# A change to a kernel

A Trainium2 kernel in raw Bass. Each change is traced through the code before it is run; then its result is given, and at the end why.

## The inputs

From the reference program:

~~~python
kernel_name = 'mk_flamingo_gated_d2_seqx_r8_927d6c'
~~~

The reference program's inputs, by name, type and shape:

~~~text
x: float32 [2, 512, 128]
ctx_1024: float32 [2, 154, 128]
g_xattn: float32 [2]
g_ffn: float32 [2]
L0_xattn_Wq: float32 [128, 1024]
L0_xattn_Wk: float32 [128, 1024]
L0_xattn_Wv: float32 [128, 1024]
L0_xattn_Wo: float32 [1024, 128]
L0_xattn_bo: float32 [128]
L0_xattn_q_gamma: float32 [64]
L0_xattn_q_beta: float32 [64]
L0_xattn_k_gamma: float32 [64]
L0_xattn_k_beta: float32 [64]
L0_ffn_w_router: float32 [8, 128]
L0_ffn_w_gate: float32 [256, 128]
L0_ffn_w_down: float32 [8, 128, 256]
L1_xattn_fm_w: float32 [8, 8]
L1_xattn_fm_b: float32 [8]
L1_xattn_fc_w: float32 [128, 256]
L1_xattn_fc_b: float32 [128]
L1_ffn_Wr: float32 [128, 8]
L1_ffn_br: float32 [8]
L1_ffn_W1: float32 [8, 128, 512]
L1_ffn_b1: float32 [8, 512]
L1_ffn_W2: float32 [8, 512, 128]
L1_ffn_b2: float32 [8, 128]
~~~

## The kernel

This version passes the check below. Parts that the changes do not touch are left out, as marked.

~~~python
from contextlib import ExitStack
import numpy as np
import concourse.bass as bass
from concourse import mybir
ALU = mybir.AluOpType
ACT = mybir.ActivationFunctionType
AX = mybir.AxisListType
F32 = mybir.dt.float32
F16 = mybir.dt.float16
BF16 = mybir.dt.bfloat16
U32 = mybir.dt.uint32
P = 128
B, N, D = 2, 512, 128
M = 154
KA, KC, KCP = 128, 26, 32
KW = KA + KCP
TB = N // P
T = B * TB
NH, HD = 16, 64
G = 4
NG = NH // G
GT = B * NG
EPS = 1e-5
# ... lines 24 to 26 left out
FD = 16
NB = (N * B + E1 * (P - 1)) // P
WS = 64.0
ROW = {}
# ... lines 31 to 35 left out
ROWS = _at
def build(nc, x_d, out_d, rows_d, ident_d, tri_d, ctx_d, wq_d, wk_d, wv_d, wo_d, fm_d,
          wgate_d, wdown_d, wrouter_d, fcw_d, wr_d, w1_d, b1_d, w2_d, b2_d):
    with ExitStack() as ctx:
        def sb(name, shape, dt=F32):
            return ctx.enter_context(nc.sbuf_tensor(name, shape, dt))
        def sem(name):
            return ctx.enter_context(nc.semaphore(name))
# ... lines 44 to 46 left out
        e32 = sb("e32", [P, G + 1, N])
        eh = sb("eh", [P, 2, G + 1, N], F16)
        el = sb("el", [P, 2, G + 1, N], F16)
        e_flat = e32[:].rearrange("p a b -> p (a b)")
        eh_flat = eh[:].rearrange("p z a b -> p (z a b)").bitcast(F32)
# ... lines 52 to 60 left out
        def row(name):
            a, b = ROW[name]
            return rows[:, a:b]
        ident16 = sb("ident16", [P, P], F16)
        identb = sb("identb", [P, P], BF16)
        big = sb("big", [P, 5 * 2048 + T * NH * P], F16)
        wsp = big[:, 0:5 * 2048].rearrange("p (i v n) -> p i v n", i=5, v=2)
        c16 = sb("c16", [P, 2, 2 * B * P], F16)
        th = sb("th", [P, 4])
        hmean = sb("hmean", [P, 2, NH])
# ... lines 71 to 79 left out
        km = work[:, 0:4096].rearrange("p (c h a d) -> p c h a d", c=2, h=NH, a=2)
        kT = sb("kT", [P, 2, B, NH, KW], F16)
        qn = work[:, 6144:8192].rearrange("p (z h d) -> p z h d", z=2, h=NH)
        qs = big[:, 5 * 2048:].rearrange("p (t h a d) -> p t h a d", t=T, h=NH, a=2)
        qT = sb("qT", [P, 3, G, N], F16)
        va = sb("va", [P, 2, B, NH, HD + 1], F16)
        vc = sb("vc", [P, 2, B, NH, HD + 1], F16)
        mx = sb("mx", [P, 2, TB, G])
        m12 = sb("m12", [P, 2, TB, 2, G], BF16)
        mT = sb("mT", [2 * G, 2, N], BF16)
        kf = e_flat[:, 0:2 * G * KW].rearrange("p (z h k) -> p z h k", z=2, h=G)
# ... lines 91 to 97 left out
        onesb = sb("onesb", [P, P], BF16)
        wgs = sb("wgs", [P, 2, F0], F16)
        fcs = sb("fcs", [P, 2, 2 * D], F16)
        gt = sb("gt", [P, 8, T, 8])
        g1 = sb("g1", [P, 4, T])
# ... lines 103 to 109 left out
        hs = work[:, 0:2048].rearrange("p (c n) -> p c n", c=2)
        hh0 = work[:, 2048:4096].bitcast(F16).rearrange("p (c v n) -> p c v n", c=2, v=2)
        yw = work[:, 4096:6144].rearrange("p (z e d) -> p z e d", z=2, e=E0)
        fk = stage[:, 4096:5120].rearrange("p (c h d) -> p c h d", c=2 * B, h=NH)
# ... lines 114 to 122 left out
        va1, vc1 = (v[:].rearrange("p v b h d -> p (v b h d)")[:, 0:B * NH * 3 * V1].bitcast(BF16)
                    .rearrange("p (b h a d) -> p b h a d", b=B, h=NH, a=3) for v in (va, vc))
        fms = sb("fms", [P, 2, D], F16)
        osum1 = work[:, 0:T * NH * 3 * V1].rearrange("p (t h d) -> p t h d", t=T, h=NH)
        os1 = stage[:, 0:T * NH * V1].rearrange("p (t h d) -> p t h d", t=T, h=NH)
# ... lines 128 to 146 left out
        xs_d = nc.dram_tensor("sorted_tokens", (NB * P, D), F32, kind="Internal").ap()
        ys_d = nc.dram_tensor("sorted_outputs", (NB * P, D), F32, kind="Internal").ap()
        ps = ctx.enter_context(nc.psum_tensor("ps", [P, 8, 512], F32))
# ... lines 150 to 245 left out
        def per_layer(name):
            return [sem(f"{name}{k}") for k in range(2)]
        s_qt = per_layer("queries_transposed")
        s_qea = per_layer("queries_out_act")
        s_qed = per_layer("queries_out_dve")
        s_s1 = per_layer("scores_for_max")
        s_mx = per_layer("maxima")
        s_ms = per_layer("maxima_split")
        s_mt = per_layer("maxima_transposed")
        s_md = per_layer("maxima_in_stacks")
        s_me = per_layer("maxima_out")
        s_s2 = per_layer("scores_a")
        s_s2c = per_layer("scores_c")
        s_e = per_layer("exps_a")
        s_ec = per_layer("exps_c")
        s_eha = per_layer("exps_hi_act")
        s_ehp = per_layer("exps_hi_pool")
        s_el = per_layer("exps_lo")
        s_pv = per_layer("weighted_values")
        s_pve = per_layer("weighted_values_out")
        s_on = sem("heads_normalised")
        s_ot = sem("heads_transposed")
# ... lines 268 to 273 left out
        s_bo = sem("bias_added")
        s_x = sem("residual_updated")
        JOBS = (("kv", 0), ("kv", 1), ("q", 0), ("q", 1), ("q", 2), ("q", 3), ("kv", 2), ("kv", 3),
                ("q", 4), ("q", 5), ("q", 6), ("q", 7))
        NJ = len(JOBS)
        KTJOB = (3, 4, 5, 6, 9, 10, 11, 12)
        PROJ = []
        for _n in range(NJ):
            kind, i = JOBS[_n]
            PROJ.append(("k" if kind == "kv" else "q", i))
            if _n and JOBS[_n - 1][0] == "kv":
                PROJ.append(("km", JOBS[_n - 1][1]))
            if kind == "kv":
                PROJ.append(("v", i))
        def job_of(what, i):
            return JOBS.index(("q" if what == "q" else "kv", i))
        def pair(n):
            b = 2 * (n % 3)
            return ps[:, b:b + 2, :]
        def pair_of(what, i):
            return pair(PROJ.index((what, i)))
        kT1 = kT[:].bitcast(BF16)
        q_stack = (qs.rearrange("p t h a d -> p t h (a d)"), qs1.rearrange("p t h a d -> p t h (a d)"))
        q_T = (qT[:], qT[:].bitcast(BF16))
        ident_q = (ident16, identb)
        QK = (P, 6 * FD)
        SCALE = (1.0, D ** -0.5)
        KPARTS = ((kT[:, 0], kT[:, 1]), (kT1[:, 0],))
        QM = (P - 1, 6 * FD)
        SK = (P, P)
        VW = (HD + 1, 3 * (FD + 1))
        osums = (osum, osum1)
        def pv_parts(k, b, h, c):
            if k == 0:
                v = vc if c else va
                return ((0, v[:, 0, b, h, :]), (0, v[:, 1, b, h, :]), (1, v[:, 0, b, h, :]))
            v = (vc1 if c else va1)[:, b, h].rearrange("p a d -> p (a d)")
            return ((0, v), (1, v[:, 0:2 * V1]))
        def groups():
            return range(-2, GT + 1)
        def where(g, j):
            return G * g + j, g // NG, G * (g % NG) + j
        MROWS = (1, 2)
        m_T = (mT[:].bitcast(F16), mT[:])
        m_1 = (m12[:].bitcast(F16), m12[:])
        def attention_pe(pe, k):
            qTk = q_T[k]
            def scores_for_max(g, j):
                i, b, h = where(g, j)
                if j == 0:
                    pe.wait_ge(s_qea[k], g + 1)
                if j == 2:
                    pe.wait_ge(s_qed[k], g + 1)
                for half in range(2):
                    if i:
                        pe.wait_ge(s_mx[k], 2 * (i - 1) + half + 1)
                    for u in range(2):
                        t = 2 * half + u
                        last = pe.matmul(ps[:, half, u * M:u * M + M], qTk[0:QK[k], g % 3, j, t * P:t * P + P],
                                         KPARTS[k][0][0:QK[k], b, h, 0:M], start=True, stop=True)
                    last.then_inc(s_s1[k], 1)
            def scores(g, j):
                i, b, h = where(g, j)
                if j == 0:
                    pe.wait_ge(s_md[k], 16 * MROWS[k] * (g + 1))
                if i >= 2:
                    pe.wait_ge(s_e[k], i - 1)
                n = len(KPARTS[k])
                for q, kk in enumerate(KPARTS[k]):
                    last = pe.matmul(ps[:, 2 + i % 2, :], kk[0:SK[k], b, h, 0:KA], qTk[0:SK[k], g % 3, j, :],
                                     start=(q == 0), stop=(q == n - 1))
                last.then_inc(s_s2[k], 1)
            def scores_c(g):
                if g:
                    pe.wait_ge(s_ec[k], g)
                n = len(KPARTS[k])
                for q, kk in enumerate(KPARTS[k]):
                    for j in range(G):
                        i, b, h = where(g, j)
                        last = pe.matmul(ps[KCP * j:KCP * j + KCP, 4, :], kk[0:SK[k], b, h, KA:KW],
                                         qTk[0:SK[k], g % 3, j, :], start=(q == 0), stop=(q == n - 1),
                                         tile_position=(0, KCP * j))
                last.then_inc(s_s2c[k], 1)
            def stacks_ready(b):
                if k == 0:
                    pe.wait_ge(s_ql, TB * (b + 1))
                    pe.wait_ge(s_kl, NG * (b + 1))
                else:
                    pe.wait_ge(s_qd, 3 * (b + 1))
                    pe.wait_ge(s_qa, 2 * (b + 1))
                    pe.wait_ge(s_qp, b + 1)
            def queries_in(g, half):
                if g % NG == 0 and half == 0:
                    stacks_ready(g // NG)
                if half:
                    pe.wait_ge(s_qea[k], g + 1)
                elif g:
                    pe.wait_ge(s_me[k], g)
                o = ps[:, 5, :].bitcast(BF16 if k else F16)
                for u in range(2):
                    h = G * (g % NG) + 2 * half + u
                    for t in range(TB):
                        last = pe.transpose(o[0:QK[k], u * N + t * P:u * N + t * P + P],
                                            q_stack[k][:, TB * (g // NG) + t, h, :], ident_q[k][:])
                last.then_inc(s_qt[k], 1)
            def times_values(g, j):
                i, b, h = where(g, j)
                if j == 0:
                    pe.wait_ge(s_el[k], (G + 1) * (g + 1))
                if i >= 2:
                    pe.wait_ge(s_pve[k], i - 1)
                for t in range(TB):
                    out = ps[:, 6 + i % 2, t * VW[k]:(t + 1) * VW[k]]
                    prods = []
                    for c, (slot, lo, hi) in enumerate(((j, 0, KA), (G, KCP * j, KCP * j + KC))):
                        for part, v in pv_parts(k, b, h, c):
                            prods.append(((eh, el)[part][lo:hi, g % 2, slot, t * P:t * P + P], v[lo:hi]))
                    for n, (w, v) in enumerate(prods):
                        last = pe.matmul(out[:, 0:v.shape[1]], w, v, start=(n == 0), stop=(n == len(prods) - 1))
                last.then_inc(s_pv[k], 1)
            def maxima_in(g):
                pe.wait_ge(s_ms[k], g + 1)
                pe.wait_ge(s_qed[k], g + 1)
                o = ps[:, 5, :].bitcast(BF16 if k else F16)
                for t in range(TB):
                    last = pe.transpose(o[0:MROWS[k] * G, t * P:t * P + P],
                                        m_1[k][:, g % 2, t, 0:MROWS[k]].rearrange("p a j -> p (a j)"), ident_q[k][:])
                last.then_inc(s_mt[k], 1)
            for it in groups():
                ahead, now, behind = 0 <= it + 1 < GT, 0 <= it < GT, 0 <= it - 1 < GT
                if ahead:
                    scores_for_max(it + 1, 1)
                if now:
                    scores(it, 0)
                if ahead:
                    scores_for_max(it + 1, 2)
                if now:
                    scores(it, 1)
                if ahead:
                    scores_for_max(it + 1, 3)
                if behind:
                    times_values(it - 1, 0)
                if now:
                    scores(it, 2)
                if ahead:
                    maxima_in(it + 1)
                if now:
                    scores_c(it)
                    scores(it, 3)
                if behind:
                    times_values(it - 1, 1)
                if it + 2 < GT:
                    queries_in(it + 2, 0)
                if behind:
                    times_values(it - 1, 2)
                if it + 2 < GT:
                    queries_in(it + 2, 1)
                    scores_for_max(it + 2, 0)
                if behind:
                    times_values(it - 1, 3)
        def queries_out(eng, k, g, half):
            o = ps[:, 5, :].bitcast(BF16 if k else F16)[0:QK[k], :].rearrange("p (u n) -> p u n", u=2)
            dst = q_T[k][0:QK[k], g % 3, 2 * half:2 * half + 2, :]
            eng.wait_ge(s_qt[k], 2 * g + half + 1)
            if half == 0:
                eng.activation(dst, o, ACT.Copy).then_inc(s_qea[k], 1)
            else:
                eng.tensor_copy(dst, o).then_inc(s_qed[k], 1)
        def maxima_to_stacks(sp, k, g):
            sp.wait_ge(s_me[k], g + 1)
            for a in range(MROWS[k]):
                sp.dma_start(q_T[k][QM[k] + a:QM[k] + a + 1, g % 3, :, :],
                             m_T[k][G * a:G * a + G, g % 2, :]).then_inc(s_md[k], 16)
        ORDER = (0, 1, 2, G, 3)
        def e32_free(eng, k, g, j):
            if g:
                eng.wait_ge(s_el[k], (G + 1) * (g - 1) + ORDER.index(j) + 1)
        def attention_act(act, k, beside=None):
            def exps(g, j):
                if k == 0 and g == 0 and j == 0:
                    act.wait_ge(s_kl, GT)
                i = G * g + j
                act.wait_ge(s_s2[k], i + 1)
                e32_free(act, k, g, j)
                act.activation(e32[:, j, :], ps[:, 2 + i % 2, :], ACT.Exp, scale=SCALE[k]).then_inc(s_e[k], 1)
            def exps_c(g):
                act.wait_ge(s_s2c[k], g + 1)
                e32_free(act, k, g, G)
                act.activation(e32[:, G, :], ps[:, 4, :], ACT.Exp, scale=SCALE[k]).then_inc(s_ec[k], 1)
            def values_out(g, j):
                i, b, h = where(g, j)
                act.wait_ge(s_pv[k], i + 1)
                act.activation(osums[k][:, TB * b:TB * b + TB, h, :],
                               ps[:, 6 + i % 2, 0:TB * VW[k]].rearrange("p (t d) -> p t d", t=TB),
                               ACT.Copy).then_inc(s_pve[k], 1)
            for it in groups():
                ahead, now, behind = 0 <= it + 1 < GT, 0 <= it < GT, 0 <= it - 1 < GT
                if now:
                    exps(it, 0)
                    exps(it, 1)
                    act.wait_ge(s_e[k], G * it + 1)
                    if it >= 2:
                        act.wait_ge(s_pv[k], G * (it - 1))
                    act.activation(eh[:, it % 2, 0, :], e32[:, 0, :], ACT.Copy).then_inc(s_eha[k], 1)
                if behind:
                    values_out(it - 1, 0)
                if now:
                    exps(it, 2)
                if ahead:
                    act.wait_ge(s_mt[k], it + 2)
                    if it >= 1:
                        act.wait_ge(s_md[k], 16 * MROWS[k] * it)
                    act.activation(m_T[k][0:MROWS[k] * G, (it + 1) % 2, :],
                                   ps[0:MROWS[k] * G, 5, :].bitcast(BF16 if k else F16)[:, 0:N],
                                   ACT.Copy).then_inc(s_me[k], 1)
                if now:
                    exps_c(it)
                    exps(it, 3)
                if it + 2 < GT:
                    queries_out(act, k, it + 2, 0)
                if behind:
                    values_out(it - 1, 1)
                if behind:
                    values_out(it - 1, 2)
                    values_out(it - 1, 3)
                if now and beside:
                    beside(it)
        def attention_pool(pool, k, beside=None):
            for g in range(GT):
                for j in ORDER[1:]:
                    if j == G:
                        pool.wait_ge(s_ec[k], g + 1)
                    else:
                        pool.wait_ge(s_e[k], G * g + j + 1)
                    if g >= 2:
                        pool.wait_ge(s_pv[k], G * (g - 1))
                    pool.tensor_scalar(eh[:, g % 2, j, :], e32[:, j, :], 1.0, 0.0, ALU.mult, ALU.add)\
                        .then_inc(s_ehp[k], 1)
                if beside:
                    beside(g)
        def attention_dve(dve, k, link):
            def lo(g):
                for n, j in enumerate(ORDER):
                    if n == 0:
                        dve.wait_ge(s_eha[k], g + 1)
                        if g >= 2:
                            dve.wait_ge(s_pv[k], G * (g - 1))
                    else:
                        dve.wait_ge(s_ehp[k], G * g + n)
                    dve.tensor_tensor(el[:, g % 2, j, :], e32[:, j, :], eh[:, g % 2, j, :], ALU.subtract)\
                       .then_inc(s_el[k], 1)
            def maxima(g, heads):
                for j in heads:
                    i = G * g + j
                    for half in range(2):
                        dve.wait_ge(s_s1[k], 2 * i + half + 1)
                        dve.tensor_reduce(mx[:, g % 2, 2 * half:2 * half + 2, j],
                                          ps[:, half, 0:2 * M].rearrange("p (u m) -> p u m", u=2),
                                          AX.X, ALU.max).then_inc(s_mx[k], 1)
            def maxima_split(g):
                dve.wait_ge(s_mx[k], 2 * G * (g + 1))
                if g >= 2:
                    dve.wait_ge(s_mt[k], g - 1)
                hi = m_1[k][:, g % 2, :, 0, :]
                if k == 0:
                    dve.tensor_copy(hi, mx[:, g % 2]).then_inc(s_ms[k], 1)
                else:
                    link(dve.tensor_copy(hi, mx[:, g % 2]))
                    dve.tensor_tensor(m_1[k][:, g % 2, :, 1, :], mx[:, g % 2], hi, ALU.subtract).then_inc(s_ms[k], 1)
            for it in groups():
                if 0 <= it + 1 < GT:
                    maxima(it + 1, range(1, G))
                    maxima_split(it + 1)
                if 0 <= it < GT:
                    lo(it)
                if it + 2 < GT:
                    maxima(it + 2, (0,))
                    queries_out(dve, k, it + 2, 1)
        on = qs_flat[:, 8192:12288].bitcast(F32)\
            .rearrange("p (z n) -> p z n", z=2)
        HCH = (NH * HD // P, NH * FD // P)
        oT = qs_flat[:, 12288:16384].rearrange("p (z l n) -> p z l n", z=2, l=2)
        def project_out_pe(pe, k, weights):
            C = HCH[k]
            for t in range(T + 1):
                if t < T:
                    if t % 2:
                        pe.wait_ge(s_onp, 4 * k + t // 2 + 1)
                    else:
                        pe.wait_ge(s_on, 4 * k + t // 2 + 1)
                    if t >= 2:
# ... lines 565 to 580 left out
        def project_out_act(act, k):
            C = HCH[k]
            for t in range(T):
                act.wait_ge(s_ot, T * k + t + 1)
                if t >= 2:
                    act.wait_ge(s_wo, T * k + t - 1)
                act.activation(oT[:, t % 2, 0, 0:C * P], ps[:, 2 * (t % 2):2 * (t % 2) + 2, :]
                               .rearrange("p a b -> p (a b)")[:, 0:C * P], ACT.Copy).then_inc(s_oh, 1)
        def normalised(eng, k, o, r, t):
            C, W = HCH[k], o.shape[3]
            if t >= 2:
                eng.wait_ge(s_ot, T * k + t - 1)
            return eng.tensor_tensor(on[:, t % 2, 0:C * P].rearrange("p (h d) -> p h d", d=W), o[:, t],
                                     r[:, t, :].unsqueeze(2).to_broadcast([P, NH, W]), ALU.mult)
        def project_out_pool(pool, k, o, r):
            pool.wait_ge(s_rs, k + 1)
            for t in range(1, T, 2):
                normalised(pool, k, o, r, t).then_inc(s_onp, 1)
        def project_out_dve(dve, k, o, r, midway):
            C = HCH[k]
# ... lines 601 to 613 left out
        def ln_pe(pe, k):
            for t in range(T):
                pe.wait_ge(s_xn, T * k + t + 1)
                pe.transpose(ps[:, 6 + t // 4, (t % 4) * P:(t % 4 + 1) * P], xn[:, t, :], ident[:]).then_inc(s_xt, 1)
        def halves(ap):
            return (ap[:, 0:N], ap[:, N:2 * N])
        def ln_act(act, k):
            for u in range(2):
                act.wait_ge(s_xt, T * k + TB * (u + 1))
                if k in (1, 3):
                    act.activation(halves(xnT)[u], ps[:, 6 + u, :], ACT.Copy).then_inc(s_xf, 1)
                if k < 3:
                    act.activation(halves(xh[:, 0, :])[u], ps[:, 6 + u, :], ACT.Copy).then_inc(s_xhi, 1)
        def ln_dve(dve, k):
            for u in range(2):
                dve.wait_ge(s_xhi, 2 * k + u + 1)
                dve.tensor_tensor(halves(xh[:, 1, :])[u], ps[:, 6 + u, :], halves(xh[:, 0, :])[u],
                                  ALU.subtract).then_inc(s_xlo, 1)
        def router_pe(pe, k):
            pe.wait_ge(s_xf, 2 * k + 2)
            pe.wait_ge(dma["small"], 5 * 16)
            for t in range(T):
                last = pe.matmul(ps[:, 5, t * 8:t * 8 + 8], xnT[:, t * P:t * P + P], wrt[:, k, :], start=True, stop=True)
            last.then_inc(s_rt, 1)
        DVE_TILES = (3, 5, 7)
        def x0_count(t):
            return sum(u not in DVE_TILES for u in range(t + 1))
        LG, EX, GA, MA, MB, KM, CO, TM = range(8)
        def wide(ap):
            return ap.unsqueeze(2).to_broadcast([P, T, 8])
        def iota():
            return rows[:, ROW["iota"][0]:ROW["iota"][1]].unsqueeze(1).to_broadcast([P, T, 8])
# ... lines 646 to 672 left out
        def gates_act(act, k):
            act.wait_ge(s_gm, k + 1)
            act.activation(gt[:, EX], gt[:, LG], ACT.Exp).then_inc(s_ge, 1)
        block = ctx.enter_context(nc.Block())
        @block.sync
        def _(sp):
# ... lines 679 to 693 left out
            sp.dma_start(fcf.rearrange("p (c d) -> p c d", d=D), fcw_d).then_inc(dma["fcw"], 16)
            for g in range(GT):
                maxima_to_stacks(sp, 0, g)
            sp.wait_ge(s_zqb, 1)
# ... lines 698 to 700 left out
            for e in range(E1):
                if e >= 2:
                    for g in range(3) if e == 2 else (e,):
                        maxima_to_stacks(sp, 1, g)
                    sp.wait_ge(s_wl, 2 * (e - 1))
# ... lines 706 to 708 left out
            for q in range(2):
                b0, b1 = 8 * q, min(8 * q + 8, NB)
                sp.dma_start(xs_rows[:, b0:b1, :], xs_d[b0 * P:b1 * P].rearrange("(b p) d -> p b d", p=P))\
                  .then_inc(s_xl[q], 16)
            for q in range(4):
                b0, b1 = 4 * q, min(4 * q + 4, NB)
                sp.wait_ge(s_ye, b1)
                sp.dma_start(ys_d[b0 * P:b1 * P].rearrange("(b p) d -> p b d", p=P), ys_rows[:, b0:b1, :])\
                  .then_inc(s_ys, 16)
            for u in range(2):
                sp.wait_ge(s_x, 6 + u)
                sp.dma_start(out_d.rearrange("(t p) d -> p t d", p=P)[:, TB * u:TB * u + TB],
                             x[:, TB * u:TB * u + TB]).then_inc(s_fin, 16)
            sp.wait_ge(s_fin, 32)
        def heads(ap):
            return ap.rearrange("p (h d) -> p h d", d=HD)
        def bc(ap, shape, axis):
            return ap.unsqueeze(axis).to_broadcast(shape)
        @block.vector
        def _(dve):
            links = [0]
            reciprocals = [0]
            def link(ins, to=None):
                if to is not None:
                    reciprocals[0] += 1
                    ins.then_inc(to, 1)
                    dve.wait_ge(to, reciprocals[0])
                    return
                links[0] += 1
                ins.then_inc(s_dve, 1)
                dve.wait_ge(s_dve, links[0])
            def rsqrt_newton(y, v, t):
                link(dve.tensor_tensor(t, y, y, ALU.mult))
                link(dve.scalar_tensor_tensor(out=t, in0=t, scalar=-0.5, in1=v, op0=ALU.mult, op1=ALU.mult))
                return dve.scalar_tensor_tensor(out=y, in0=t, scalar=1.5, in1=y, op0=ALU.add, op1=ALU.mult)
            def residual(k, u):
                dve.wait_ge(s_wo, T * k + TB * (u + 1))
                dve.wait_ge(s_bo, 2 * k + 2)
                xs = x[:, TB * u:TB * u + TB, :]
                dve.scalar_tensor_tensor(out=xs, in0=ps[:, 4 + u, :].rearrange("p (t d) -> p t d", t=TB),
                                         scalar=th[:, k:k + 1], in1=xs, op0=ALU.mult, op1=ALU.add).then_inc(s_x, 1)
                dve.wait_ge(s_x, 2 * k + u + 1)
                statistics_of(range(TB * u, TB * u + TB))
            def statistics_of(tiles, by_tile=False):
                for t in tiles:
                    if by_tile and t not in DVE_TILES:
                        dve.wait_ge(s_x0, x0_count(t))
                    i = dve.bn_stats(st[:, t, :], x[:, t, :])
                link(i)
                for t in tiles:
                    i = dve.bn_aggr(mv[:, t, :], st[:, t, :])
                if tiles[-1] == T - 1:
                    i.then_inc(s_mv, 1)
            def layernorm(k):
                dve.wait_ge(s_mv, k + 1)
                dve.tensor_scalar(lnv[:, 0, :], mv[:, :, 1], 1.0, EPS, ALU.mult, ALU.add).then_inc(s_lv, 1)
                dve.wait_ge(s_ly, k + 1)
                link(rsqrt_newton(lnv[:, 1, :], lnv[:, 0, :], lnv[:, 2, :]))
                for t in range(T):
                    dve.tensor_scalar(xn[:, t, :], x[:, t, :], mv[:, t, 0:1], lnv[:, 1, t:t + 1],
                                      ALU.subtract, ALU.mult).then_inc(s_xn, 1)
            def minus_means(w, i):
                link(dve.tensor_reduce(hmean[:, i, :], heads(w), AX.X, ALU.add, negate=True))
                return dve.tensor_scalar(hmean[:, i, :], hmean[:, i, :], 1.0 / HD, None, ALU.mult)
            def split_lo(w, k):
                dve.tensor_tensor(wsp[:, k, 1, :], w, wsp[:, k, 0, :], ALU.subtract).then_inc(s_wlo, 1)
# ... lines 775 to 780 left out
            L = HD - 1
# ... lines 782 to 804 left out
            def statistics(n):
                kind, i = JOBS[n]
                dst = ssk[:, 0, i, :] if kind == "kv" else ssq[:, 0, i, :]
                for half in range(2):
                    dve.wait_ge(s_sqr, 2 * n + half + 1)
                    hs = slice(half * NH // 2, (half + 1) * NH // 2)
                    last = dve.tensor_reduce(dst[:, hs], heads(sq[:, n % 2, :])[:, hs, :], AX.X, ALU.add)
                link(last)
                dve.tensor_scalar(dst, dst, 1.0 / HD, EPS, ALU.mult, ALU.add).then_inc(s_ss, 1)
            def normalised(n):
                kind, i = JOBS[n]
                dve.wait_ge(s_ry, n + 1)
                if kind == "kv":
# ... lines 818 to 820 left out
                    for half in range(2):
                        hs = slice(half * NH // 2, (half + 1) * NH // 2)
                        dve.wait_ge(s_proj, 2 * PROJ.index(("km", i)) + half + 1)
                        dve.tensor_tensor(km[:, i % 2, hs, 0, :], heads(pair_of("km", i)[:, half, :]),
                                          bc(ssk[:, 1, i, hs], [P, NH // 2, HD], 2), ALU.mult).then_inc(s_km, 1)
                else:
                    link(rsqrt_newton(ssq[:, 1, i, :], ssq[:, 0, i, :], ssq[:, 2, i, :]))
                    if i >= 2:
# ... lines 829 to 834 left out
            for n in range(NJ + 2):
# ... lines 836 to 844 left out
                if n < NJ and JOBS[n][0] == "kv":
                    c = JOBS[n][1]
                    dve.wait_ge(s_vh, c + 1)
                    v = vc if c % 2 else va
                    pv = pair_of("v", c).rearrange("p a (h d) -> p (a h) d", d=HD)
                    dve.tensor_tensor(v[:, 1, c // 2, :, 0:HD], pv, v[:, 0, c // 2, :, 0:HD],
# ... lines 851 to 855 left out
            attention_dve(dve, 0, link)
            dve.wait_ge(s_pve[0], B * NH)
            link(dve.reciprocal(rsum[:], osum[:, :, :, HD]), s_rs)
            project_out_dve(dve, 0, osum[:, :, :, 0:HD], rsum, lambda: residual(0, 0))
# ... lines 860 to 862 left out
            def hidden_lo(c):
                dve.wait_ge(s_h0, c + 1)
                dve.tensor_tensor(hh0[:, c, 1, :], hs[:, c, :], hh0[:, c, 0, :], ALU.subtract).then_inc(s_l0, 1)
# ... lines 866 to 877 left out
            for t in range(T):
# ... lines 879 to 900 left out
                if t == 3:
# ... lines 902 to 904 left out
                    for c in range(2 * B):
                        v = (vc1 if c % 2 else va1)[:, c // 2]
                        for part, slot in enumerate((0, 1, 4)):
                            last = dve.tensor_copy(v[:, :, part, 0:FD], ks[:, c, :, slot, :])
                    last.then_inc(s_kd, 1)
# ... lines 910 to 916 left out
            for b in range(B):
                ts = slice(TB * b, TB * b + TB)
                dve.wait_ge(s_qa, 2 * b + 1)
                link(dve.tensor_tensor(rq[:, ts], fq[:, ts], qs1[:, ts, :, 0, :], ALU.subtract))
# ... lines 921 to 924 left out
            attention_dve(dve, 1, link)
            dve.wait_ge(s_os, GT - 2)
            for g in (GT - 2, GT - 1):
                i, b, h = where(g, 0)
                dve.wait_ge(s_pve[1], G * (g + 1))
                for t in range(TB * b, TB * b + TB):
                    last = dve.tensor_reduce(os1[:, t, h:h + G], osum1[:, t, h:h + G].rearrange("p h (a d) -> p h d a", a=3),
                                             AX.X, ALU.add)
# ... lines 933 to 941 left out
            NBL, FIRST, BASE, END = range(4)
            def w8(ap, axis):
                return ap.unsqueeze(axis).to_broadcast([P, 8, 8])
            link(dve.tensor_tensor(e88[:], w8(total, 2), w8(row("k128"), 1), ALU.is_gt))
            link(dve.tensor_reduce(e8[:, NBL], e88[:], AX.X, ALU.add))
            link(dve.tensor_tensor(e88[:], w8(e8[:, NBL], 1), row("before").rearrange("p (a b) -> p a b", a=8), ALU.mult))
# ... lines 948 to 956 left out
            link(dve.tensor_reduce(bexp[:, 0], boh[:], AX.X, ALU.add))
            link(dve.tensor_scalar(bexp[:, 1], bexp[:, 0], float(E1 - 1), None, ALU.min))
            dve.tensor_copy(bexp_i[:], bexp[0:1, 1]).then_inc(s_be, 1)
            link(dve.tensor_tensor(boh[:], row("iota").unsqueeze(1).to_broadcast([P, NB, E1]),
# ... lines 961 to 973 left out
            for q in range(4):
                b0, b1 = 4 * q, min(4 * q + 4, NB)
                dve.wait_ge(s_bh, q + 1)
                dve.tensor_tensor(xsT[:, 1, b0 * P:b1 * P], ps[:, 6 + q % 2, 0:(b1 - b0) * P], xsT[:, 0, b0 * P:b1 * P],
# ... lines 978 to 983 left out
            for u in range(2):
                dve.wait_ge(s_yg[u], 16 * TB)
                dve.wait_ge(s_x, 5)
                xu = x[:, TB * u:TB * u + TB, :]
                dve.scalar_tensor_tensor(out=xu, in0=y_tok[:, TB * u:TB * u + TB, :], scalar=th[:, 3:4], in1=xu,
                                         op0=ALU.mult, op1=ALU.add).then_inc(s_x, 1)
        @block.gpsimd
        def _(pool):
# ... lines 992 to 997 left out
            def cast(dst, src):
                return pool.tensor_scalar(dst, src, 1.0, 0.0, ALU.mult, ALU.add)
# ... lines 1000 to 1050 left out
            def link(ins):
                links[0] += 1
                ins.then_inc(s_pool, 1)
                pool.wait_ge(s_pool, links[0])
            pool.wait_ge(dma["wgate"], 16)
            pool.wait_ge(dma["wdown"], 16)
            pool.wait_ge(s_qt[0], 2 * GT)
            wd_hi, wd_lo = (wds[:, w].rearrange("p c n -> p (c n)") for w in range(2))
            for w, hi, lo in ((wgf, wgs[:, 0, :], wgs[:, 1, :]), (wdf, wd_hi, wd_lo)):
# ... lines 1060 to 1084 left out
            for b in range(B):
                ts = slice(TB * b, TB * b + TB)
                pool.wait_ge(s_fq, 2 * b + 2)
                cast(qs1[:, ts, :, 1, :], fq[:, ts]).then_inc(s_qp, 1)
            def weights_lo(e):
                pool.wait_ge(s_wh, e + 1)
                for v in range(2):
                    pool.tensor_tensor(w1s[:, e, 1, 512 * v:512 * v + 512], w1f[:, e % 2, v, :],
                                       w1s[:, e, 0, 512 * v:512 * v + 512], ALU.subtract).then_inc(s_wl, 1)
            def parts_summed(g):
                i, b, h = where(g, 0)
                pool.wait_ge(s_pve[1], G * (g + 1))
                o3 = osum1[:, TB * b:TB * b + TB, h:h + G]
                o1 = os1[:, TB * b:TB * b + TB, h:h + G]
                link(pool.tensor_tensor(o1, o3[:, :, :, 0:V1], o3[:, :, :, V1:2 * V1], ALU.add))
                pool.tensor_tensor(o1, o1, o3[:, :, :, 2 * V1:3 * V1], ALU.add).then_inc(s_os, 1)
            def beside(g):
                if g >= 2:
                    parts_summed(g - 2)
                if g < GT - 1:
                    weights_lo(g)
            attention_pool(pool, 1, beside)
# ... lines 1107 to 1119 left out
            for t in range(T):
                pool.indirect_dma_start(out=y_tok[:, t, :], out_offset=None, in_=ys_d,
                                        in_offset=bass.IndirectOffsetOnAxis(ap=slots_i[:, t:t + 1], axis=0))\
                    .then_inc(s_yg[t // TB], 16)
        @block.scalar
        def _(act):
            links = [0]
            def link(ins):
                links[0] += 1
                ins.then_inc(s_act, 1)
                act.wait_ge(s_act, links[0])
            def rsqrt_first(y, v):
                link(act.activation(y, v, ACT.Ln))
                return act.activation(y, y, ACT.Exp, scale=-0.5)
# ... lines 1134 to 1137 left out
            act.wait_ge(dma["ctx"], 16)
            act.activation(c16[:, 0, :], ctxT.rearrange("p a b -> p (a b)"), ACT.Copy).then_inc(s_chi, 1)
            act.wait_ge(s_wc, 1)
            act.activation(wsp[:, 1, 0, :], wk, ACT.Copy).then_inc(s_whi, 1)
            act.wait_ge(dma["wv"], 16)
            act.activation(wsp[:, 3, 0, :], wv, ACT.Copy).then_inc(s_whi, 1)
            act.wait_ge(s_wkm, 2)
            act.activation(wsp[:, 2, 0, :], wkm, ACT.Copy).then_inc(s_whi, 1)
            for n in range(NJ + 2):
                if n < NJ:
                    kind, i = JOBS[n]
                    what = "k" if kind == "kv" else "q"
                    if n >= 2:
                        act.wait_ge(s_ss, n - 1)
# ... lines 1152 to 1155 left out
                if 0 <= n - 1 < NJ:
                    kind, i = JOBS[n - 1]
                    act.wait_ge(s_ss, n)
                    st_ = ssk if kind == "kv" else ssq
                    rsqrt_first(st_[:, 1, i, :], st_[:, 0, i, :]).then_inc(s_ry, 1)
                if n < NJ and JOBS[n][0] == "kv":
                    c = JOBS[n][1]
                    act.wait_ge(s_proj, 2 * (PROJ.index(("v", c)) + 1))
                    v = vc if c % 2 else va
                    pv = pair_of("v", c).rearrange("p a (h d) -> p (a h) d", d=HD)
                    act.activation(v[:, 0, c // 2, :, 0:HD], pv, ACT.Copy).then_inc(s_vh, 1)
                if n == 0:
                    act.wait_ge(s_wc, 2)
                    act.activation(wsp[:, 0, 0, :], wq, ACT.Copy).then_inc(s_whi, 1)
                    act.wait_ge(s_lv, 1)
                    rsqrt_first(lnv[:, 1, :], lnv[:, 0, :]).then_inc(s_ly, 1)
                if n == 1:
                    ln_act(act, 0)
                if 0 <= n - 2 < NJ and JOBS[n - 2][0] == "q":
                    t = JOBS[n - 2][1]
                    act.wait_ge(s_qn, 2 * (t + 1))
                    act.activation(qs[:, t, :, 0, 0:HD - 1], qn[:, t % 2, :, 0:HD - 1], ACT.Copy).then_inc(s_qh, 1)
                if n in KTJOB:
                    g = KTJOB.index(n)
# ... lines 1180 to 1187 left out
                    if g == 0:
                        act.wait_ge(s_zs, 16)
                    act.activation(kT[:, 0, b, h:h + G, :], kf[:, g % 2, :, :], ACT.Copy).then_inc(s_kh, 1)
                if n == NJ - 2:
                    act.wait_ge(dma["wo"], 16)
                    act.activation(wsp[:, 4, 0, :], wo, ACT.Copy).then_inc(s_whi, 1)
            attention_act(act, 0)
            project_out_act(act, 0)
            def layernorm(k):
                act.wait_ge(s_lv, k + 1)
                rsqrt_first(lnv[:, 1, :], lnv[:, 0, :]).then_inc(s_ly, 1)
                ln_act(act, k)
            layernorm(1)
            act.preload_act_table(ACT.Silu)
            for c in range(2):
# ... lines 1203 to 1205 left out
                act.wait_ge(s_hs, c + 1)
                act.activation(hh0[:, c, 0, :], hs[:, c, :], ACT.Copy).then_inc(s_h0, 1)
            act.preload_act_table_set("natural_log_exp_and_others")
            gates_act(act, 0)
# ... lines 1210 to 1213 left out
            for slot in (0, 2, 5):
                act.activation(ks[:, :, :, slot, :], fk, ACT.Copy).then_inc(s_ka, 1)
            act.wait_ge(s_kd, 1)
            for slot in (1, 3):
                act.activation(ks[:, :, :, slot, :], rk, ACT.Copy).then_inc(s_ka, 1)
            for g in range(GT):
                act.wait_ge(s_k1, g + 1)
                b, h = g // NG, G * (g % NG)
                act.activation(kT1[0:6 * FD, 0, b, h:h + G, :],
                               ps[:, 6 + g % 2, :].bitcast(BF16)[0:6 * FD, 0:G * KW].rearrange("p (h k) -> p h k", h=G),
                               ACT.Copy).then_inc(s_k1e, 1)
            act.wait_ge(s_k1, GT)
            act.activation(qT[QM[1]:P].bitcast(F32).rearrange("p z j n -> p (z j n)").rearrange("p (a n) -> p a n", n=P),
                           ident[QM[1]:P].unsqueeze(1).to_broadcast([P - QM[1], 3 * G * N // 2 // P, P]),
                           ACT.Copy, scale=0.0).then_inc(s_m1, 1)
            layernorm(2)
            act.wait_ge(s_zqb, 1)
            for b in range(B):
                ts = slice(TB * b, TB * b + TB)
                act.activation(fq[:, ts, :, 0:8], zq[:, ts], ACT.Exp).then_inc(s_fq, 1)
                act.activation(fq[:, ts, :, 8:16], zq[:, ts], ACT.Exp, scale=-1.0).then_inc(s_fq, 1)
                act.wait_ge(s_fq, 2 * b + 2)
                act.activation(qs1[:, ts, :, 0, :], fq[:, ts], ACT.Copy).then_inc(s_qa, 1)
                act.activation(qs1[:, ts, :, 4, :], fq[:, ts], ACT.Copy).then_inc(s_qa, 1)
            def weights_hi(e):
                act.wait_ge(dma_e[e % 2], 32 * (e // 2 + 1))
                act.activation(w1s[:, e, 0, :], w1f[:, e % 2].rearrange("p v n -> p (v n)"), ACT.Copy).then_inc(s_wh, 1)
            attention_act(act, 1, weights_hi)
            project_out_act(act, 1)
# ... lines 1243 to 1245 left out
            for q in range(4):
                b0, b1 = 4 * q, min(4 * q + 4, NB)
                act.wait_ge(s_bt, q + 1)
                act.activation(xsT[:, 0, b0 * P:b1 * P], ps[:, 6 + q % 2, 0:(b1 - b0) * P], ACT.Copy).then_inc(s_bh, 1)
            act.wait_ge(s_b1, 1)
            def block_out(b):
                act.wait_ge(s_y1, b + 1)
                act.activation(ys_rows[:, b, :], ps[:, 2 + b % 2, 0:D], ACT.Copy).then_inc(s_ye, 1)
            for b in range(NB):
                act.wait_ge(s_h1p, b + 1)
# ... lines 1256 to 1265 left out
        def _(pe):
# ... lines 1267 to 1269 left out
            def project(n, xs, k):
                for half in range(2):
                    banks_free(n - 3, half)
                    for i, (a, w) in enumerate(((0, 0), (0, 1), (1, 0))):
                        last = pe.matmul(pair(n)[:, half, :], xs[a], wsp[:, k, w, half * 512:half * 512 + 512],
                                         start=(i == 0), stop=(i == 2))
                    last.then_inc(s_proj, 1)
            def keys_transposed(g):
                b, h0 = g // NG, G * (g % NG)
                if g == 0:
                    pe.wait_ge(s_ones, 7)
                    pe.wait_ge(s_xlo, 2)
                else:
                    pe.wait_ge(s_kf, g)
                pe.wait_ge(s_km2, 2 * b + 2)
                for j in range(G):
                    for c, (w, at) in enumerate(((KA, 0), (KCP, KA))):
                        o = (j % 2) * KW + at
                        last = pe.transpose(ps[:, 6 + j // 2, o:o + w],
                                            km[0:w, c, h0 + j].rearrange("p a d -> p (a d)"), ident[0:w, 0:w])
                last.then_inc(s_kt, 1)
            def banks_free(n, half):
                if n < 0:
                    return
                what, i = PROJ[n]
                if what == "k":
                    pe.wait_ge(s_sqr, 2 * job_of(what, i) + half + 1)
                elif what == "km":
                    pe.wait_ge(s_km, 2 * i + half + 1)
                elif what == "v":
                    pe.wait_ge(s_vl, i + 1)
                else:
                    pe.wait_ge(s_qn, 2 * i + half + 1)
            pe.wait_ge(s_chi, 1)
            for n, (what, i) in enumerate(PROJ):
                if n == 0:
                    pe.wait_ge(s_wlo, 1)
# ... lines 1307 to 1309 left out
                if (what, i) == ("v", 0):
                    pe.wait_ge(s_wlo, 2)
                if (what, i) == ("q", TB):
                    pe.wait_ge(s_xlo, 2)
                if (what, i) == ("q", 0):
                    pe.wait_ge(s_xlo, 1)
                    pe.wait_ge(s_clo, 2)
                if what == "q":
                    project(n, [xh[:, j, i * P:i * P + P] for j in range(2)], 0)
                else:
                    project(n, [c16[:, j, i * P:i * P + P] for j in range(2)], {"k": 1, "km": 2, "v": 3}[what])
                if (what, i) == ("v", 1):
                    pe.wait_ge(s_coc, 1)
                    ln_pe(pe, 0)
                if what in "qv" and job_of(what, i) in KTJOB:
                    keys_transposed(KTJOB.index(job_of(what, i)))
            keys_transposed(GT - 1)
            pe.wait_ge(s_qn, 2 * T)
            pe.wait_ge(s_kf, GT)
            pe.wait_ge(s_ones, 6)
            pe.wait_ge(s_cst, 2)
# ... lines 1331 to 1333 left out
            HILO = ((0, 0), (0, 1), (1, 0))
# ... lines 1335 to 1337 left out
            for c in range(2):
                for u in range(2):
                    for i, (w, a) in enumerate(HILO):
                        last = pe.matmul(ps[:, 2 * c + u, :], wgs[:, w, c * P:(c + 1) * P],
                                         xh[:, a, u * 512:u * 512 + 512], start=(i == 0), stop=(i == 2))
                last.then_inc(s_hp, 1)
            router_pe(pe, 0)
            def positions():
                pe.wait_ge(s_mk, 1)
                for t in range(T):
                    for u in range(t + 1):
                        last = pe.matmul(ps[:, 4, t * 8:t * 8 + 8], trib[:] if u == t else onesb[:], maskb[:, u, :],
                                         start=(u == 0), stop=(u == t))
                last.then_inc(s_cum, 1)
                pe.wait_ge(s_fms, 1)
                for c in range(2 * B):
                    for i, (a, w) in enumerate(HILO):
                        last = pe.matmul(ps[:, 5, c * P:(c + 1) * P], c16[:, a, c * P:(c + 1) * P], fms[:, w, :],
                                         start=(i == 0), stop=(i == 2))
# ... lines 1357 to 1359 left out
            for t in range(T):
# ... lines 1361 to 1370 left out
                if t == 0:
                    positions()
            for g in range(GT):
                if g == 0:
                    pe.wait_ge(s_ka, 5)
# ... lines 1376 to 1379 left out
                for j in range(G):
                    for c, (w, at) in enumerate(((KA, 0), (KCP, KA))):
                        last = pe.transpose(o[0:6 * FD, j * KW + at:j * KW + at + w],
                                            ks[0:w, 2 * (g // NG) + c, G * (g % NG) + j].rearrange("p a d -> p (a d)"),
                                            identb[0:w, 0:w])
                last.then_inc(s_k1, 1)
            pe.wait_ge(s_k1e, GT)
            ln_pe(pe, 2)
            pe.wait_ge(s_xlo, 6)
# ... lines 1389 to 1418 left out
            def block_in(q):
                pe.wait_ge(s_xl[q // 2], 16)
                if q >= 2:
                    pe.wait_ge(s_bl, q - 1)
                for b in range(4 * q, min(4 * q + 4, NB)):
                    last = pe.transpose(ps[:, 6 + q % 2, (b % 4) * P:(b % 4 + 1) * P], xs_rows[:, b, :], ident[:])
                last.then_inc(s_bt, 1)
            def block_hidden(b):
                if b >= 2:
                    pe.wait_ge(s_h1, HC1 * (b - 1))
                for c in range(HC1):
                    for i, (v, a) in enumerate(HILO):
                        w = w1s[:, bass.ds(expert[b], 1), v, c * P:(c + 1) * P].rearrange("p a n -> p (a n)")
                        last = pe.matmul(ps[:, b % 2, c * P:(c + 1) * P], w, xsT[:, a, b * P:(b + 1) * P],
                                         start=(i == 0), stop=(i == 2))
                last.then_inc(s_h1p, 1)
            def block_output(b):
                pe.wait_ge(s_h1l, b + 1)
                if b >= 2:
                    pe.wait_ge(s_ye, b - 1)
                m = 0
                for c in range(HC1):
                    for a, v in HILO:
                        w = w1s[:, bass.ds(expert[b], 1), v, 512 + c * P:512 + (c + 1) * P].rearrange("p a n -> p (a n)")
                        last = pe.matmul(ps[:, 2 + b % 2, 0:D], hT[:, b % 4, a, c * P:(c + 1) * P], w,
                                         start=(m == 0), stop=(m == 3 * HC1 - 1))
                        m += 1
                last.then_inc(s_y1, 1)
# ... lines 1447 to 1456 left out
NAMES = ("rows", "ident", "tri", "ctx", "wq", "wk", "wv", "wo", "fm", "wgate", "wdown", "wrouter",
         "fcw", "wr", "w1", "b1", "w2", "b2")
def laid_out(i):
    f = {k: np.asarray(v) for k, v in i.items()}
    row = np.zeros((1, ROWS), np.float32)
    for name, v in (("bo", f["L0_xattn_bo"]), ("gq", f["L0_xattn_q_gamma"]), ("bq", f["L0_xattn_q_beta"]),
                    ("gk", f["L0_xattn_k_gamma"]), ("bk", f["L0_xattn_k_beta"]), ("gx", f["g_xattn"]),
                    ("gf", f["g_ffn"]), ("fmb", np.tile(f["L1_xattn_fm_b"], NH)), ("fcb", f["L1_xattn_fc_b"]),
# ... lines 1465 to 1486 left out
def kernel(**inputs):
    from concourse import bacc
    from concourse.bass_utils import run_bass_kernel_spmd
    nc = bacc.Bacc("TRN2", target_bir_lowering=False, num_devices=1)
    arrays = {k: np.ascontiguousarray(v) for k, v in laid_out(inputs).items()}
    aps = {k: nc.dram_tensor(k + "_in", v.shape, mybir.dt.from_np(v.dtype), kind="ExternalInput").ap()
           for k, v in arrays.items()}
    out = nc.dram_tensor("out", (B * N, D), F32, kind="ExternalOutput").ap()
    build(nc, aps["x"], out, *[aps[k] for k in NAMES])
    r = run_bass_kernel_spmd(nc, [{k + "_in": v for k, v in arrays.items()}], core_ids=[0])
    return r.results[0]["out"].reshape(B, N, D)
~~~

## The check

Each version is built for the chip and then run in the instruction-level simulator with its race detector on. The run must end, and the outputs must be finite and agree with the reference within bounds. A version can fail by a data race, a semaphore race, a deadlock, NaN or inf, wrong values, a read of memory that it has not written, or a refusal by the build. The simulator fills memory that was never written with NaN and refuses most reads of bytes that still belong to an earlier tile.

## Change 1, to the kernel above

~~~diff
--- before.py
+++ after.py
@@ -316,6 +316,7 @@
         MROWS = (1, 2)
         m_T = (mT[:].bitcast(F16), mT[:])
         m_1 = (m12[:].bitcast(F16), m12[:])
+        m_ps = tuple(ps[0:MROWS[k] * G, 7, :].bitcast(dt)[:, 0:N] for k, dt in enumerate((F16, BF16)))
         def attention_pe(pe, k):
             qTk = q_T[k]
             def scores_for_max(g, j):
@@ -368,7 +369,7 @@
                 if half:
                     pe.wait_ge(s_qea[k], g + 1)
                 elif g:
-                    pe.wait_ge(s_me[k], g)
+                    pe.wait_ge(s_qed[k], g)
                 o = ps[:, 5, :].bitcast(BF16 if k else F16)
                 for u in range(2):
                     h = G * (g % NG) + 2 * half + u
@@ -382,6 +383,8 @@
                     pe.wait_ge(s_el[k], (G + 1) * (g + 1))
                 if i >= 2:
                     pe.wait_ge(s_pve[k], i - 1)
+                if j == 1:
+                    pe.wait_ge(s_me[k], min(g + 3, GT))
                 for t in range(TB):
                     out = ps[:, 6 + i % 2, t * VW[k]:(t + 1) * VW[k]]
                     prods = []
@@ -393,43 +396,43 @@
                 last.then_inc(s_pv[k], 1)
             def maxima_in(g):
                 pe.wait_ge(s_ms[k], g + 1)
-                pe.wait_ge(s_qed[k], g + 1)
-                o = ps[:, 5, :].bitcast(BF16 if k else F16)
+                if g >= 3:
+                    pe.wait_ge(s_pve[k], G * (g - 2))
                 for t in range(TB):
-                    last = pe.transpose(o[0:MROWS[k] * G, t * P:t * P + P],
+                    last = pe.transpose(m_ps[k][:, t * P:t * P + P],
                                         m_1[k][:, g % 2, t, 0:MROWS[k]].rearrange("p a j -> p (a j)"), ident_q[k][:])
                 last.then_inc(s_mt[k], 1)
             for it in groups():
                 ahead, now, behind = 0 <= it + 1 < GT, 0 <= it < GT, 0 <= it - 1 < GT
+                if now:
+                    scores(it, 0)
                 if ahead:
                     scores_for_max(it + 1, 1)
                 if now:
-                    scores(it, 0)
+                    scores(it, 1)
                 if ahead:
                     scores_for_max(it + 1, 2)
                 if now:
-                    scores(it, 1)
+                    scores(it, 2)
                 if ahead:
                     scores_for_max(it + 1, 3)
+                if now:
+                    scores_c(it)
                 if behind:
                     times_values(it - 1, 0)
-                if now:
-                    scores(it, 2)
                 if ahead:
                     maxima_in(it + 1)
                 if now:
-                    scores_c(it)
                     scores(it, 3)
-                if behind:
-                    times_values(it - 1, 1)
                 if it + 2 < GT:
                     queries_in(it + 2, 0)
                 if behind:
-                    times_values(it - 1, 2)
+                    times_values(it - 1, 1)
                 if it + 2 < GT:
                     queries_in(it + 2, 1)
                     scores_for_max(it + 2, 0)
                 if behind:
+                    times_values(it - 1, 2)
                     times_values(it - 1, 3)
         def queries_out(eng, k, g, half):
             o = ps[:, 5, :].bitcast(BF16 if k else F16)[0:QK[k], :].rearrange("p (u n) -> p u n", u=2)
@@ -475,25 +478,21 @@
                     if it >= 2:
                         act.wait_ge(s_pv[k], G * (it - 1))
                     act.activation(eh[:, it % 2, 0, :], e32[:, 0, :], ACT.Copy).then_inc(s_eha[k], 1)
+                    exps(it, 2)
+                    exps_c(it)
                 if behind:
                     values_out(it - 1, 0)
-                if now:
-                    exps(it, 2)
                 if ahead:
                     act.wait_ge(s_mt[k], it + 2)
                     if it >= 1:
                         act.wait_ge(s_md[k], 16 * MROWS[k] * it)
-                    act.activation(m_T[k][0:MROWS[k] * G, (it + 1) % 2, :],
-                                   ps[0:MROWS[k] * G, 5, :].bitcast(BF16 if k else F16)[:, 0:N],
-                                   ACT.Copy).then_inc(s_me[k], 1)
+                    act.activation(m_T[k][0:MROWS[k] * G, (it + 1) % 2, :], m_ps[k], ACT.Copy).then_inc(s_me[k], 1)
                 if now:
-                    exps_c(it)
                     exps(it, 3)
                 if it + 2 < GT:
                     queries_out(act, k, it + 2, 0)
                 if behind:
                     values_out(it - 1, 1)
-                if behind:
                     values_out(it - 1, 2)
                     values_out(it - 1, 3)
                 if now and beside:
~~~

### Trace

1. Hunks in order.
- New `m_ps`: views of PSUM bank 7, partitions 0:4 (k=0, F16) or 0:8 (k=1, BF16), 512 columns.
- `queries_in`: half 0 for g>0 waits `s_qed[k] >= g` instead of `s_me[k] >= g` before bank 5 is written.
- `times_values`: j==1 additionally waits `s_me[k] >= min(g + 3, GT)`.
- `maxima_in`: output moves from bank 5 to bank 7. The `s_qed >= g+1` wait goes; `s_pve >= G*(g-2)` comes for g>=3.
- PE loop: new order of scores, scores_c, values and queries.
- ACT loop: `exps(it,2)` and `exps_c(it)` move before `values_out(it-1,0)`; the maxima copy reads `m_ps[k]`.

2. Constants: GT = 2*4 = 8, G = 4. New PE order for one `it`: S0, max(it+1,1), S1, max 2, S2, max 3, scores_c, V(it-1,0), maxima_in(it+1), S3, queries_in(it+2,0), V1, queries_in(it+2,1), max(it+2,0), V2, V3. New ACT order: exps 0, 1, eh copy, exps 2, exps_c, values_out 0, maxima copy(it+1), exps 3, queries_out(it+2,0), values_out 1, 2, 3.

3. Is `m_ps` legal? The old ACT operand was `ps[0:MROWS[k] * G, 5, :].bitcast(...)[:, 0:N]`; only the bank index differs. 512 two-byte columns occupy 1 KiB of the 2 KiB bank. The transpose dtype still matches `ident_q[k]`, unit step with even runs, as the Trainium skill's PSUM page requires for 2-byte transposes. The comprehension reads `MROWS`, defined just above it, and `ps`. All 4 or 8 rows and all 512 columns are written by four transposes before ACT reads them behind `s_mt >= it + 2`. No unwritten byte is read.

4. Bank 7 holds values with odd i, that is j=1 and j=3 (`6 + i % 2`). May maxima_in(g) overwrite values not yet evacuated? At it=g-1 the last earlier bank-7 values are V(it-2,3) = V(g-3,3). `s_pve >= G*(g-2)` is met only after values_out(g-3,3). For g=3: s_pve>=4, all of group 0; for g=7: s_pve>=20, all of group 4. For g=0,1,2 no V with odd i has been issued: V(0,1) comes at it=1 after maxima_in(2). The bank is evacuated.

5. May values overwrite maxima unread by ACT? V(it-1,1) has g=it-1 and waits s_me>=it+2, the copy of maxima(it+1), just written. g=0: 3; g=3: 6; g=5: 8; g=6 and 7: min gives 8. V(.,3) follows in the same queue. Between maxima_in(0), (1) and (2) there are no such values, so the question is whether maxima_in(1) can hit bank 7 while ACT reads maxima 0. Before it, scores(0,0) waits `s_md >= 16*MROWS*1`, raised by the DMA behind `sp.wait_ge(s_me[k], g + 1)`; the copy is done. Likewise scores(1,0) orders maxima_in(2) after copy 1. Same-bank PE/ACT overlap, the collision the PSUM page warns of, is excluded.

6. Does a bank-7 transpose clear bits of an open accumulation? A transpose clears the bank's written-bits. Each V product group runs from start to stop within `times_values`, and maxima_in is issued between V0 (bank 6) and V1. No group is open in bank 7.

7. First use of bank 7 in each layer is now earlier. Layer 0: `keys_transposed` used banks 6 and 7; the PE waits `s_kf >= GT` after its last call, and `keys_transposed(g)` itself relies on `s_kf >= g` to reuse those banks. keys_transposed and its readers are partly left out, but that count frees the bank. Layer 1: key transposes are drained by `pe.wait_ge(s_k1e, GT)`, ln_pe(2) by `s_xlo >= 6`, whose DVE read follows the ACT read via s_xhi. The query projection lines are left out; its outputs feed `zq`, and ACT waits `s_zqb >= 1` before the s_qa increments that `stacks_ready(0)` demands. Printed lines show no leftover reader.

8. Bank 5 now holds only queries. queries_in(g,0) follows both readers of group g-1: DVE by `s_qed >= g`, ACT by the earlier `s_qea >= g` in queries_in(g-1,1). Half 1 waits s_qea>=g+1 over the region half 0 filled. For g=1: s_qed>=1, from DVE at it=-2. No overlap.

9. What else did the removed waits order? For k=0 `queries_out` writes row 127 of qT and the maxima DMA later overwrites it. Could the DMA run ahead of DVE's half-1 copy? `scores_for_max(g,2)` still waits `s_qed >= g+1`; its s_s1 feeds maxima(g,2), then s_ms, maxima_in(g), s_mt, the ACT copy, s_me and the DMA. The order survives, and the reads of row 127 by scores_for_max(g,3) are also behind s_ms. Slot reuse: queries_out(it+2) writes slot (it-1)%3, last read by scores(it-1,*) and scores_c(it-1), all before queries_in(it+2) in PE order and matmuls complete in order; s_qt carries this.

10. The m_T slot and s_md: copy(it+1) waits groups 0..it-1. Could partial increments of group `it` satisfy it? ACT has already passed exps(it,0), whose scores waited for all of s_md through group it, so at that point nothing older is in flight. And DMA(it+1) begins only after PE passed the s_md wait in scores(it,0), since maxima_in(it+1) is later on PE. The counts are unambiguous.

11. Deadlock, middle trip it=3. S0 needs DMA of maxima 3 (copied in ACT it=2) and exps(2,2). max(4,1..3) needs DVE maxima(4,0) and queries_out(4,1) from DVE it=2. S1 needs exps(2,3), S2 exps(3,0); ACT's eh copy needs s_pv>=8, V(1,3) from PE it=2. exps 2 and exps_c need S2 and scores_c, both issued before V(2,0), so the ACT move does not wait on a later PE item. Their e32_free waits need lo(2), in DVE it=2. V(2,0) needs s_el>=15, lo(2). maxima_in(4) needs split(4), before lo(3) on DVE, and s_pve>=8, values_out(1,3) from ACT it=2. ACT copy 4 then needs only values_out(2,0), i.e. V(2,0). S3 needs exps 1. V1 needs s_me>=5, copy 4, which ACT reaches before exps 3. queries_in(5,1) needs queries_out(5,0), which follows exps 3, already served by S3. max(5,0) needs maxima(4,3), already done. V2 needs values_out 0; V3 needs values_out 1, after V1. No cycle.

12. Ends. it=-2: queries_in(0,0), (0,1), max(0,0). it=-1: max(0,1..3), maxima_in(0) with no s_pve wait, queries_in(1,0) on s_qed>=1. it=7: no maxima; V(6,1) waits s_me>=8, supplied by copy 7 at it=6. it=8: only V(7,*), ACT only values_out(7,*). In layer 1 Pool's `weights_lo(g)` waits weights_hi(g) at the end of ACT it=g, which needs V(g-1,3) and no Pool group g+1. SP's s_wl>=2(e-1) comes from weights_lo(e-2), after maxima_to_stacks(e), so the e-th weight load arrives before ACT it=e needs it without a cycle.

13. After attention, project_out starts behind s_pve reaching all 32 heads; its partly omitted lines (project_out_pe, project_out_dve) are untouched, and bank 5 and bank 7 have no later attention reader. e32/eh/el dependencies keep their waits: `e32_free`, s_eha, s_ehp, s_pv.

14. Weighing: no fault found. The riskiest new access is maxima_in writing bank 7 between two uses by values; `s_pve[k], G * (g - 2)` closes one side and `s_me[k], min(g + 3, GT)` the other, with the s_md wait in scores covering the first groups. The residue is the unprinted bank-7 use before layer 1. The forecast is a pass.

Verdict before the run: it passes the check (chance of passing: 90 in 100).

### Result

The version passed the check.

## Why change 1 passed

A near version failed with a data race:

~~~text
PsumBankConflict: PSUM bank conflict (core 0): Activation READ(ps) and the earlier PE WRITE(ps) both use PSUM bank 6, partitions 0-31, and nothing orders them: the earlier instruction is PE instruction #361 and engine Activation is only synchronized with PE instructions through #349.
Prior Instruction I-3342 :  PE Matmult out=[dt.float16@ps_set+6800:[[8192, 4], [1, 128]]] in=[dt.float16@ident16_set:[[128, 128], [1, 128]], dt.float16@m12_set+8:[[64, 128], [1, 4]]] start_tensor_calc=True stop_tensor_calc=True is_transpose=True tile_size=(128, 32) tile_position=(0, 0) 
[cut]
~~~

From that version to this one (the hunks that bear on the fault; one other is left out):

~~~diff
--- before.py
+++ after.py
@@ -317,6 +317,5 @@
         m_T = (mT[:].bitcast(F16), mT[:])
         m_1 = (m12[:].bitcast(F16), m12[:])
-        m_ps = tuple(ps[:, 6:8, :].bitcast(dt)[0:MROWS[k] * G, :, 2 * TB * (HD + 2):2 * TB * (HD + 2) + 2 * P]
-                     for k, dt in enumerate((F16, BF16)))
+        m_ps = tuple(ps[0:MROWS[k] * G, 7, :].bitcast(dt)[:, 0:N] for k, dt in enumerate((F16, BF16)))
         def attention_pe(pe, k):
             qTk = q_T[k]
@@ -385,4 +384,6 @@
                 if i >= 2:
                     pe.wait_ge(s_pve[k], i - 1)
+                if j == 1:
+                    pe.wait_ge(s_me[k], min(g + 3, GT))
                 for t in range(TB):
                     out = ps[:, 6 + i % 2, t * VW[k]:(t + 1) * VW[k]]
@@ -396,42 +397,41 @@
             def maxima_in(g):
                 pe.wait_ge(s_ms[k], g + 1)
-                if g:
-                    pe.wait_ge(s_me[k], g)
+                if g >= 3:
+                    pe.wait_ge(s_pve[k], G * (g - 2))
                 for t in range(TB):
-                    last = pe.transpose(m_ps[k][:, t // 2, (t % 2) * P:(t % 2) * P + P],
+                    last = pe.transpose(m_ps[k][:, t * P:t * P + P],
                                         m_1[k][:, g % 2, t, 0:MROWS[k]].rearrange("p a j -> p (a j)"), ident_q[k][:])
                 last.then_inc(s_mt[k], 1)
             for it in groups():
                 ahead, now, behind = 0 <= it + 1 < GT, 0 <= it < GT, 0 <= it - 1 < GT
+                if now:
+                    scores(it, 0)
                 if ahead:
                     scores_for_max(it + 1, 1)
                 if now:
-                    scores(it, 0)
+                    scores(it, 1)
                 if ahead:
                     scores_for_max(it + 1, 2)
-                if it + 2 < GT:
-                    queries_in(it + 2, 0)
                 if now:
-                    scores(it, 1)
+                    scores(it, 2)
                 if ahead:
                     scores_for_max(it + 1, 3)
+                if now:
+                    scores_c(it)
                 if behind:
                     times_values(it - 1, 0)
-                if now:
-                    scores(it, 2)
-                    scores_c(it)
                 if ahead:
                     maxima_in(it + 1)
                 if now:
                     scores(it, 3)
+                if it + 2 < GT:
+                    queries_in(it + 2, 0)
                 if behind:
                     times_values(it - 1, 1)
                 if it + 2 < GT:
                     queries_in(it + 2, 1)
+                    scores_for_max(it + 2, 0)
                 if behind:
                     times_values(it - 1, 2)
-                if it + 2 < GT:
-                    scores_for_max(it + 2, 0)
-                if behind:
                     times_values(it - 1, 3)
         def queries_out(eng, k, g, half):
~~~

The easiest place to break was the new sharing of a value bank by maxima and values. Two waits hold bank 7: `pe.wait_ge(s_pve[k], G * (g - 2))` makes each maxima transpose follow the ACT read of `values_out(g - 3, 3)`, and `pe.wait_ge(s_me[k], min(g + 3, GT))` makes values with j == 1 follow the ACT copy of the maxima. For g < 3 no bank-7 values of that layer have yet been issued.

The near version spread `m_ps` over banks 6 and 7, starting at two-byte column 528 (byte 1056), past the 1040 bytes of layer-0 values. Offset 6800 is 6·1024 + 528 + 128: transpose t = 1, in bank 6. `m12_set+8` gives an even g. In its `maxima_in` the only wait beside `s_ms` was `s_me[k], g`, which does not cover `values_out`. The reader is likely `values_out(0, 0)` against `maxima_in(2)`. After the last matmul of `times_values(0, 0)` come 2 matmuls of `scores`, 8 of `scores_c`, then transposes t = 0 and t = 1: 12 in all, matching #349 to #361 if the ids count only these.

The rule, in the message and the Trainium skill's PSUM page alike, goes by bank and quadrant; disjoint columns do not help.

On a chip. No chip run of this version is shown, and a pass in the simulator leaves that open.

The trace in hindsight. Steps 4 and 5 decided it: they find the two waits around bank 7 and cover groups 0 to 2, where `s_pve` is not waited on, through the `s_md` wait in `scores`. Recounted: g = 3 needs 4 and g = 7 needs 20; the `s_me` bound is 3, 6, 8 for g = 0, 3, 5. The middle trip in step 11 also recounts (`s_el` 15, `s_pve` 8, `s_me` 5).



Steps 7, 12 and 13 rested partly on left-out lines: bank use before layer 1, the weight loads on SP, and the output projection. The pass settles those doubts for the simulator only.

To carry over. When a PSUM result moves into a bank that another stage also uses, check waits in both directions by whole bank and quadrant, even where columns are disjoint: the new write after the old reader, and the old writer after the new reader, including the first groups where a wait is skipped.
